# A change to a kernel

A Trainium2 kernel in raw Bass. Each change is traced through the code before it is run; then its result is given, and at the end why.

## The inputs

From the reference program:

~~~python
kernel_name = 'mk_macaron_d1_jaxref_r4_7d5bcb'
_drawn_inputs = setup_inputs
def setup_inputs(seed: int=0):
    np.random.seed(seed)
    _w = jnp.asarray
    def _L0_attn_setup():
        import jax, jax.numpy as jnp
        import numpy as np
        LOCAL_RADIUS = 127
        TOKENS_PER_BLOCK = 16
        NEG = -1000000000.0
        def _concat_3_blocks(x):
            p = jnp.pad(x, [(0, 0), (1, 1), (0, 0), (0, 0), (0, 0)])
            return jnp.concatenate([p[:, :-2], p[:, 1:-1], p[:, 2:]], axis=2)
        def _softmax_with_extra_logit(x, axis=-1):
            m = jnp.maximum(jax.lax.stop_gradient(x.max(axis, keepdims=True)), 0)
            unnorm = jnp.exp(x - m)
            denom = unnorm.sum(axis, keepdims=True) + jnp.exp(-m)
            return unnorm / denom
        key = jax.random.key(seed)
        ks = jax.random.split(key, 5)
        B, L, D, H, dh = (2, 1024, 256, 16, 64)
        return {'x': jax.random.normal(ks[0], (B, L, D), jnp.float32), 'Wq': jax.random.normal(ks[1], (D, H, dh), jnp.float32) * 0.02, 'Wk': jax.random.normal(ks[2], (D, H, dh), jnp.float32) * 0.02, 'Wv': jax.random.normal(ks[3], (D, H, dh), jnp.float32) * 0.02, 'Wo': jax.random.normal(ks[4], (H, dh, D), jnp.float32) * 0.02}
    _L0_attn_in = _L0_attn_setup()
    def _L0_ffn_setup():
        import jax, jax.numpy as jnp
        import numpy as np
        EPS = 1e-08
        def _ternary_linear(x, w):
            alpha = jnp.mean(jnp.abs(w))
            w_t = jnp.sign(w) * (jnp.abs(w) > 0.5 * alpha).astype(w.dtype)
            w_q = w + jax.lax.stop_gradient(w_t - w)
            d = x.shape[-1]
            rms = jnp.sqrt(jnp.sum(x * x, axis=-1, keepdims=True)) / jnp.sqrt(jnp.asarray(d, x.dtype))
            x_norm = x / (rms + EPS)
            return jnp.einsum('bsd,fd->bsf', x_norm, w_q)
        key = jax.random.key(seed)
        k1, k2, k3 = jax.random.split(key, 3)
        d_model, d_ff = (256, 1024)
        B, S = (4, 1024)
        x = jax.random.normal(k1, (B, S, d_model), dtype=jnp.float32)
        w_up = jax.random.normal(k2, (d_ff, d_model), dtype=jnp.float32) * 0.02
        w_down = jax.random.normal(k3, (d_model, d_ff), dtype=jnp.float32) * 0.02
        return {'x': x, 'w_up': w_up, 'w_down': w_down}
    _L0_ffn_in = _L0_ffn_setup()
    _d = {'L0_attn_x': _L0_attn_in['x'], 'L0_attn_Wq': _L0_attn_in['Wq'], 'L0_attn_Wk': _L0_attn_in['Wk'], 'L0_attn_Wv': _L0_attn_in['Wv'], 'L0_attn_Wo': _L0_attn_in['Wo'], 'L0_ffn_w_up': _L0_ffn_in['w_up'], 'L0_ffn_w_down': _L0_ffn_in['w_down']}
    _x0 = _d['L0_attn_x']
    _d['L0_attn_x'] = jax.random.normal(jax.random.fold_in(jax.random.key(seed), 1), (4, 2048, 256), dtype=_x0.dtype)
    del _x0
    return _d
def setup_inputs(seed=0):
    import zlib
    import numpy as np
    out = dict(_drawn_inputs(seed))
    spreads = {}
    factors = {'L0_attn_Wq': 2.959, 'L0_attn_Wk': 3.139}
    for name, (base, spread) in spreads.items():
        noise = np.random.default_rng([zlib.crc32(name.encode()), seed]).standard_normal(out[name].shape)
        drawn = base * np.exp(spread * noise) if base else spread * noise
        out[name] = jnp.asarray(drawn.astype(out[name].dtype))
    for name, factor in factors.items():
        out[name] = (out[name] * factor).astype(out[name].dtype)
    return out
~~~

## The kernel

This version passes the check below. Parts that the changes do not touch are left out, as marked.

~~~python
import concourse.bass as bass
import numpy as np
from concourse import mybir
from contextlib import ExitStack
F32 = mybir.dt.float32
F16 = mybir.dt.float16
BF16 = mybir.dt.bfloat16
I32 = mybir.dt.int32
U16 = mybir.dt.uint16
ALU = mybir.AluOpType
ACT = mybir.ActivationFunctionType
AX_X = mybir.AxisListType.X
# ... lines 13 to 15 left out
P = 128
D = 256
KD = D // P
FF = 1024
NF = FF // P
H, DH = 16, 64
HD = H * DH
NPAIR = H // 2
BATCH, SEQ = 4, 2048
NBLK = BATCH * SEQ // P
BLK_PER_BATCH = SEQ // P
TB = 4
TOK = TB * P
NTILE = NBLK // TB
GROUP = 16
GPB = P // GROUP
LN_EPS = 1e-5
RMS_EPS = 1e-8
NEG = -1.0e30
FRONT, BEHIND = 1, 3
HI, LO = 0, 1
INNER, FIRST, LAST = 0, 1, 2
LEFT, SIDE_TILE, OWN, RIGHT = range(4)
PRELOADED = 2
class Persistent:
    def __init__(self, nc, ctx):
        def sb(name, shape, dt):
            return ctx.enter_context(nc.sbuf_tensor(name, shape, dt))
        self.x = sb("x_resident", [P, FRONT + NBLK + BEHIND, D], F32)
        self.w_up = sb("w_up_ternary_T", [P, KD, FF], F16)
        self.w_down = sb("w_down_ternary_T", [P, NF, D], F16)
# ... lines 47 to 52 left out
        self.group16 = sb("group_one_hot", [P, GPB], F16)
# ... lines 54 to 56 left out
    def block(self, n):
        if isinstance(n, int):
            return self.x[:, FRONT + n, :]
        return self.x[:, bass.ds(n + FRONT, 1), :].rearrange("p a d -> p (a d)")
def prepare(nc, w, x_in, wq, wk, wv, wo, w_up, w_down):
    with ExitStack() as ctx:
        def sb(name, shape, dt):
            return ctx.enter_context(nc.sbuf_tensor(name, shape, dt))
        def sem(name):
            return ctx.enter_context(nc.semaphore(name))
# ... lines 67 to 80 left out
        turned = [ctx.enter_context(nc.psum_tensor(f"turned{i}", [P, 4, P], F16)) for i in range(2)]
        up_loaded, down_loaded = sem("up_loaded"), sem("down_loaded")
        raw_loaded = [sem(f"raw_{n}_loaded") for n in "qkvo"]
        x_loaded = sem("first_x_loaded")
# ... lines 85 to 87 left out
        dve_step, tern_ready = sem("dve_step"), sem("tern_ready")
        inv2_ready, high_ready = sem("inv2_ready"), sem("high_ready")
        turn_done, turn_copied = sem("turn_done"), sem("turn_copied")
        block = ctx.enter_context(nc.Block())
        @block.sync
        def _(sp):
            sp.dma_start(raw_up[:], w_up.rearrange("(c p) d -> p c d", p=P)).then_inc(up_loaded, 16)
            sp.dma_start(raw_down[:], w_down.rearrange("(c p) f -> p c f", p=P)).then_inc(down_loaded, 16)
# ... lines 96 to 101 left out
            first = PRELOADED * TB
            sp.dma_start(w.x[:, FRONT:FRONT + first], x_in.rearrange("b (n p) d -> p (b n) d", p=P)[:, 0:first, :]
                         ).then_inc(x_loaded, 16)
            sp.wait_ge(x_loaded, 16)
        @block.gpsimd
        def _(pool):
            for t in (w.ident32, w.ident16, w.mask):
                nc.gpsimd.memset(t[:], 0.0).then_inc(pool_step, 1)
            nc.gpsimd.memset(w.group16[:], 1.0).then_inc(pool_step, 1)
# ... lines 111 to 114 left out
            nc.gpsimd.affine_select(out=w.group16[:], in_=w.group16[:], compare_op=ALU.is_ge, fill=0.0,
                                    base=0, pattern=[[-GROUP, GPB]], channel_multiplier=1).then_inc(pool_step, 1)
            pool.wait_ge(pool_step, 5)
            nc.gpsimd.affine_select(out=w.group16[:], in_=w.group16[:], compare_op=ALU.is_ge, fill=0.0,
                                    base=GROUP - 1, pattern=[[GROUP, GPB]],
# ... lines 120 to 129 left out
        def _(dve):
            steps = [0]
            def step(ins):
                steps[0] += 1
                ins.then_inc(dve_step, 1)
                dve.wait_ge(dve_step, steps[0])
            nc.vector.memset(w.x[:, 0, :], 0.0)
            nc.vector.memset(w.x[:, FRONT + NBLK:, :], 0.0)
            nc.vector.memset(w.g[:, :, :, BATCH * P:], 0.0)
            dve.wait_ge(up_loaded, 16)
            nc.vector.tensor_reduce(absum[:, 0:1], raw_up[:], AX_XY, ALU.add,
                                    apply_absolute_value=True).then_inc(absum_ready, 1)
            dve.wait_ge(down_loaded, 16)
            nc.vector.tensor_reduce(absum[:, 1:2], raw_down[:], AX_XY, ALU.add,
                                    apply_absolute_value=True).then_inc(absum_ready, 1)
            dve.wait_ge(absum_everywhere, 1)
            nc.vector.tensor_scalar(thr[:], absum_all[:], 1.0 / (FF * D), 0.5, ALU.mult, ALU.mult).then_inc(dve_step, 1)
            step(nc.vector.tensor_scalar(neg_thr[:], absum_all[:], 1.0 / (FF * D), -0.5, ALU.mult, ALU.mult))
            steps[0] += 1
            dve.wait_ge(dve_step, steps[0])
            for n, (src, dst) in enumerate(((raw_up, tern_up), (raw_down, tern_down))):
                flat_in = src[:].rearrange("p a b -> p (a b)")
                flat_out = dst[:].rearrange("p a b -> p (a b)")
                step(nc.vector.tensor_scalar(positive[:], flat_in, neg_thr[:, n:n + 1], None, ALU.is_lt))
                nc.vector.scalar_tensor_tensor(out=flat_out, in0=flat_in, scalar=thr[:, n:n + 1], in1=positive[:],
                                               op0=ALU.is_gt, op1=ALU.subtract).then_inc(tern_ready, 1)
                dve.wait_ge(tern_ready, n + 1)
            for n in range(4):
                dve.wait_ge(raw_loaded[n], 16)
                nc.vector.tensor_reduce(wmax[:, n:n + 1], raw[n][:], AX_X, ALU.max,
                                        apply_absolute_value=True).then_inc(wmax_ready, 1)
            dve.wait_ge(wmax_everywhere, 1)
            step(nc.vector.tensor_scalar(wmax[:], wmax_all[:], 2.0 ** -30, None, ALU.max))
            step(nc.vector.tensor_scalar(pow2[:].bitcast(I32), wmax[:].bitcast(I32), 0x7F800000, None, ALU.bitwise_and))
            nc.vector.tensor_scalar(inv2[:].bitcast(I32), pow2[:].bitcast(I32), -1, 0x7F000000,
                                    ALU.mult, ALU.add).then_inc(inv2_ready, 1)
            dve.wait_ge(inv2_ready, 1)
            step(nc.vector.scalar_tensor_tensor(out=w.qk_scale[:], in0=pow2[:, 0:1], scalar=DH ** -0.5,
                                                in1=pow2[:, 1:2], op0=ALU.mult, op1=ALU.mult))
            nc.vector.tensor_scalar(w.neg_qk_scale[:], w.qk_scale[:], -1.0, None, ALU.mult)
            nc.vector.tensor_tensor(w.vo_scale[:], pow2[:, 2:3], pow2[:, 3:4], ALU.mult)
            for n, dst in enumerate([*w.wqkv, w.wo]):
                flat = dst[:].rearrange("p s a b -> p s (a b)")
                dve.wait_ge(high_ready, n + 1)
                nc.vector.scalar_tensor_tensor(out=flat[:, LO], in0=raw[n][:], scalar=inv2[:, n:n + 1],
                                               in1=flat[:, HI], op0=ALU.mult, op1=ALU.subtract)
        @block.tensor
        def _(pe):
            pe.wait_ge(consts_ready, 7)
            for n in range(8):
                pe.wait_ge(tern_ready, 1 + n // 4)
                if n >= 2:
                    pe.wait_ge(turn_copied, n - 1)
                for j in range(4):
                    m = (4 * n + j) % 16
                    if n < 4:
                        k, f = divmod(m, NF)
                        src = tern_up[:, f, k * P:(k + 1) * P]
                    else:
                        f, k = divmod(m, KD)
                        src = tern_down[:, k, f * P:(f + 1) * P]
                    last = nc.tensor.transpose(turned[n % 2][:, j, :], src, w.ident16[:])
                last.then_inc(turn_done, 1)
        @block.scalar
        def _(act):
            up = w.w_up[:].rearrange("p k f -> p (k f)")
            down = w.w_down[:].rearrange("p f d -> p (f d)")
            for n in range(8):
                act.wait_ge(turn_done, n + 1)
                dst = (up if n < 4 else down)[:, (n % 4) * 512:(n % 4 + 1) * 512]
                nc.scalar.activation(dst, turned[n % 2][:].rearrange("p a b -> p (a b)"),
                                     ACT.Copy).then_inc(turn_copied, 1)
            act.wait_ge(inv2_ready, 1)
            for n, dst in enumerate([*w.wqkv, w.wo]):
                nc.scalar.activation(dst[:, HI].rearrange("p a b -> p (a b)"), raw[n][:], ACT.Copy,
                                     scale=inv2[:, n:n + 1]).then_inc(high_ready, 1)
# ... lines 206 to 211 stand in the diff
        def psum(name, shape, dt=F32):
            return ctx.enter_context(nc.psum_tensor(f"{name}_{tag}", shape, dt))
        def sem(name):
            return ctx.enter_context(nc.semaphore(f"{name}_{tag}"))
        stats = sb("stats", [P, TB, 6], F32)
        mv = sb("mean_var", [P, TB, 2], F32)
        pow_in = sb("pow_in", [P, 2, TB], F32)
        pow_exp = sb("pow_exp", [P, 3, TB], F32)
        pow_out = sb("pow_out", [P, 2, TB], F32)
# ... lines 221 to 234 stand in the diff
        stats2 = sb("stats2", [P, TB, 6], F32)
# ... lines 236 to 580 stand in the diff
    FIRST_ORDER = [SK1, V1, Q0, XTR, Q1, SV1, K0, YT1, K1, OUTP, YT0, V0]
    LAST_ORDER = [V1, Q0, XTR, Q1, K0, YT1, K1, SK0, OUTP, YT0, V0, SV0]
    SIDE_LAST, RIGHT_FIRST, OWN_FIRST = ORDERS = ((LEFT, OWN, RIGHT, SIDE_TILE), (RIGHT, LEFT, OWN, SIDE_TILE),
                                                  (OWN, RIGHT, LEFT, SIDE_TILE))
    MASK_OF = {SIDE_LAST: 0, RIGHT_FIRST: 4, OWN_FIRST: 3}
    PIECES = [[(V1, 0)], [(V1, 1)], [(Q0, 0)], [(Q0, 1)], [(XTR, 0), (Q1, 0)], [(Q1, 1)], [(K0, 0)], [(K0, 1), (YT1, 0)],
              [(K1, 0)], [(K1, 1)], [(OUTP, 0)], [(OUTP, 1)], [(OUTP, 2)], [(OUTP, 3)],
              [(YT0, 0), (V0, 0)], [(V0, 1)]]
    XTR_SLOT = 4
    FIRST_SIDE = {0: SK1, 5: SV1}
    LAST_SIDE = {9: SK0, 15: SV0}
    TURNS = (XTR, YT1, YT0)
    KEYS, QUERIES, VALUES = (K0, K1, SK0, SK1), (Q0, Q1), (V0, V1, SV0, SV1)
    SECOND = (K1, Q1, V1, SK1, SV1, YT1)
    N_PIECES = {k: 1 if k in TURNS else 4 if k == OUTP else 2 for k in range(14)}
    NI = len(PLAIN)
    RING = 4
    SIDE = RING
    U = RING * H
    ROUNDS = BLK_PER_BATCH // RING
    STATS_SLOT, NORM_SLOT = 12, 14
    SCORE_AHEAD, EXP_AHEAD, SPLIT_AHEAD, TURN_AHEAD, PV_LAG = 4, 3, 2, 1, 3
    NBUF = 4
    NPARTS = 6
    CLEARED = 1 + NBUF + NPARTS + 1 + 3
# ... lines 606 to 608 left out
    PRE_ORDER = [kind for kind, _ in PRE]
    PRE_ITEMS = len(PRE)
    with ExitStack() as ctx:
        def sb(name, shape, dt):
            return ctx.enter_context(nc.sbuf_tensor(name, shape, dt))
        def psum(name, shape, dt=F32):
            return ctx.enter_context(nc.psum_tensor(name, shape, dt))
        def sem(name):
            return ctx.enter_context(nc.semaphore(name))
        stats = sb("b_stats", [P, 6], F32)
        mv = sb("b_mean_var", [P, 2], F32)
        var_eps = sb("b_var_eps", [P, 1], F32)
        minus_half = sb("b_minus_half", [P, 1], F32)
        rstd = sb("b_rstd", [P, 1], F32)
        xn = sb("b_x_normed", [P, D], F32)
        xt = [sb(f"b_xT{n}", [P, KD, 2, P], F16) for n in range(2)]
        qs = sb("q_parts", [P, 2, 2, HD], F16)
        kr = sb("k_parts", [P, RING + 1, 2, HD], F16)
        vr = sb("v_parts", [P, RING + 1, 2, HD], F16)
        probs = [sb(f"probs{n}", [P, 4 * P], F32) for n in range(NBUF)]
        parts_of = [sb(f"probs_split{n}", [P, 2, 4 * P], F16) for n in range(NPARTS)]
        pt = [sb(f"probsT{n}", [P, 2 * 4, P], F16) for n in range(NPARTS)]
# ... lines 631 to 636 left out
        yt = sb("yT_parts", [P, 2, NPAIR, P], F16)
        score_ps = [psum(f"score_ps{n}", [P, 4 * P]) for n in range(NBUF)]
        y_ps = [psum(f"y_ps{n}", [P, HD // 2]) for n in range(2)]
        item_ps = [psum(f"item_ps{n}", [P, 4 * P]) for n in range(2)]
        class Events:
            def __init__(self, name, ahead=0):
                self.sem, self.ahead = sem(name), ahead
            def wait(self, eng, n):
                eng.wait_ge(self.sem, n + 1 + self.ahead)
# ... lines 646 to 651 left out
        turned = [sem(f"turned_back{n}") for n in range(NPARTS)]
# ... lines 653 to 658 left out
        dve_step, cleared, half_set = sem("b_dve_step"), sem("b_cleared"), sem("half_set")
        y_cleared = sem("y_cleared")
        block = ctx.enter_context(nc.Block())
        class At:
# ... lines 663 to 686 left out
            def before(self, j):
                return self.items + sum(len(o) for o in self.orders[:j])
            def place(self, j, kind):
# ... lines 690 to 695 left out
                before = sum(n >= len(prefix) for n in banked) if j >= 0 else -1
# ... lines 697 to 714 left out
        def finished(at, j, h):
            side = side_item(at, j, h)
# ... lines 717 to 744 left out
        def mask_of(at, v):
            cols = columns(place_of(at, v))
            first = MASK_OF[order_of(at, v)] * P
            return w.mask[:, first + cols.start:first + cols.stop]
        def tiles_of(at, v):
            j, place = v // H, place_of(at, v)
            slots = {LEFT: (j - 1) % RING, SIDE_TILE: SIDE, OWN: j % RING, RIGHT: (j + 1) % RING}
            tiles = [(t, slots[key]) for t, key in enumerate(order_of(at, v))]
# ... lines 753 to 762 left out
        def half(v):
            return (v % H) // (H // 2)
        @block.sync
        def _(sp):
            def turn_probs(at, v):
                plo_done.wait(sp, at.heads + v)
                pv_done.wait(sp, at.heads + v - NPARTS)
                sp.dma_start_transpose(pt[ring(at, v)][:, turned_tiles(at, v)], flat(at, v)).then_inc(turned[ring(at, v)], 16)
# ... lines 771 to 773 left out
            sp.wait_ge(cleared, CLEARED)
            for n in range(NPARTS):
                sp.dma_start_transpose(pt[n][:], parts_of[n][:].rearrange("p s n -> p (s n)")).then_inc(turned[n], 16)
                sp.wait_ge(turned[n], 16)
# ... lines 778 to 781 left out
            for v in range(TURN_AHEAD - NPARTS, TURN_AHEAD):
                sp.wait_ge(turned[ring(end, v)], turn_count(end, v))
        @block.gpsimd
        def _(pool):
            nc.gpsimd.memset(minus_half[:], -0.5).then_inc(half_set, 1)
            pool.wait_ge(half_set, 1)
            def inverse_deviation(n):
                pool.wait_ge(var_done, n + 1)
                nc.gpsimd.tensor_tensor(rstd[:], var_eps[:], minus_half[:], ALU.pow).then_inc(rstd_done, 1)
            def split_low(at, v):
                cols = columns(place_of(at, v))
                pool.wait_ge(phi_done[v % 4], at.quarters + v // 4 + 1)
                nc.gpsimd.tensor_tensor(parts_of[ring(at, v)][:, LO, low_columns(place_of(at, v))], probs[v % NBUF][:, cols],
                                        parts_of[ring(at, v)][:, HI, cols], ALU.subtract).then_inc(plo_done.sem, 1)
# ... lines 796 to 810 left out
            pool.sem_inc(plo_done.sem, NBUF)
# ... lines 812 to 816 left out
        def _(pe):
            def parts(out, left, right, tiles, n):
                for k in tiles:
                    for m, (a, b) in enumerate(((HI, HI), (HI, LO), (LO, HI))):
                        last = nc.tensor.matmul(out, left(k, a), right(k, b), start=(k == 0 and m == 0),
# ... lines 822 to 825 left out
            def project(kind, bank, source, pieces=(0, 1)):
                c = int(kind in SECOND)
                if kind not in VALUES:
                    wt = w.wqkv[1 if kind in KEYS else 0]
                    for r in range(4):
                        if r // 2 in pieces:
                            cols = slice((4 * c + r) * P, (4 * c + r + 1) * P)
                            last = parts(bank[:, r * P:(r + 1) * P], lambda k, s: wt[:, s, k, cols], source,
                                         range(KD), KD)
                else:
                    cols = slice(512 * c, 512 * c + 512)
                    last = parts(bank[:], source, lambda k, s: w.wqkv[2][:, s, k, cols], pieces, KD)
                if 1 in pieces:
                    last.then_inc(item_done, 1)
            def turn_x(bank, n):
                pe.wait_ge(xn_done, n + 1)
                for k in range(KD):
                    last = nc.tensor.transpose(bank[:, k * P:(k + 1) * P], xn[:, k * P:(k + 1) * P], w.ident32[:])
                last.then_inc(item_done, 1)
            def turn_y(h, e):
                bank = y_ps[h]
                y_done.wait(pe, e)
                for r in range(4):
                    last = nc.tensor.transpose(bank[:, r * P:(r + 1) * P], y[:, r * P:(r + 1) * P], w.ident32[:])
                last.then_inc(item_done, 1)
            def project_out(bank, turned_y, pieces=(0, 1, 2, 3)):
# ... lines 852 to 856 left out
                if 3 in pieces:
                    last.then_inc(item_done, 1)
# ... lines 859 to 887 left out
            def values(at, v):
                j, h = divmod(v, H)
                if h == 0:
                    pe.wait_ge(lo_done, at.before(j))
                if h == H // 2:
                    pe.wait_ge(lo_done, at.item(j, YT1) + 1)
                pe.wait_ge(turned[ring(at, v)], turn_count(at, v))
# ... lines 895 to 901 left out
                last.then_inc(pv_done.sem, 1)
# ... lines 903 to 962 left out
            pe.sem_inc(pv_done.sem, NPARTS + 1 - PV_LAG)
# ... lines 964 to 1192 left out
~~~

## The check

Each version is built for the chip and then run in the instruction-level simulator with its race detector on. The run must end, and the outputs must be finite and agree with the reference within bounds. A version can fail by a data race, a semaphore race, a deadlock, NaN or inf, wrong values, a read of memory that it has not written, or a refusal by the build. The simulator fills memory that was never written with NaN and refuses most reads of bytes that still belong to an earlier tile.

## Change 1, to the kernel above

~~~diff
--- before.py
+++ after.py
@@ -206,6 +206,7 @@
 def ffn_phase(nc, w, x_in=None, out=None):
     first = x_in is not None
     tag = "a" if first else "c"
+    LAG, RING_H = 3, 4
     with ExitStack() as ctx:
         def sb(name, shape, dt):
             return ctx.enter_context(nc.sbuf_tensor(f"{name}_{tag}", shape, dt))
@@ -221,14 +222,13 @@
         rms_eps = sb("rms_eps", [P, TB], F32)
         rms = sb("rms", [P, TB], F32)
         in_scale = sb("in_scale", [P, TB], F32)
-        xn = sb("x_normed", [P, TB, D], F32)
-        xt = [[sb(f"xT{s}{b}", [P, KD, TOK], F16) for b in range(2)] for s in "hl"]
-        h = sb("h", [P, NF, TOK], F32)
-        hs = [[sb(f"h{s}{b}", [P, NF, TOK], F16) for b in range(2)] for s in "hl"]
-        hsq = sb("h_squared", [P, TOK, NF + 1], F32)
-        sqsum = sb("squares_over_tiles", [P, TOK], F32)
-        ones = sb("ones", [P, P], F32)
-        ms = sb("mean_square", [P, TB], F32)
+        xn = [sb(f"x_normed{b}", [P, 2, D], F32) for b in range(2)]
+        xt = [[sb(f"xT{s}{b}", [P, KD, 2 * P], F16) for b in range(2)] for s in "hl"]
+        h = [sb(f"h{b}", [P, FF], F32) for b in range(2)]
+        h_parts = [[sb(f"h{s}{b}", [P, FF], F16) for b in range(RING_H)] for s in "hl"]
+        hT = [[sb(f"hT{s}{b}", [P, NF, P], F16) for b in range(RING_H)] for s in "hl"]
+        squares = sb("squares", [P, FF], F32)
+        ms = [sb(f"mean_square{b}", [P, TB], F32) for b in range(2)]
         h_rms = sb("h_rms", [P, TB], F32)
         h_rms_eps = sb("h_rms_eps", [P, TB], F32)
         out_scale = sb("out_scale", [P, TB], F32)
@@ -236,345 +236,285 @@
         mv2 = sb("mean_var2", [P, TB, 2], F32)
         var_eps2 = sb("var_eps2", [P, TB], F32)
         rstd2 = sb("rstd2", [P, TB], F32)
-        xn2 = sb("x_normed2", [P, TB, D], F32)
-        xn2s = [sb(f"x_normed2{s}", [P, TB, D], F16) for s in "hl"]
-        xT_ps = psum("xT_ps", [P, KD, TOK])
-        h_ps = [psum(f"h_ps{b}", [P, TOK]) for b in range(2)]
+        xn2 = [sb(f"x_normed2{b}", [P, 2, D], F32) for b in range(2)]
+        group32 = sb("group_one_hot32", [P, GPB], F32)
+        xT_ps = psum("xT_ps", [P, KD, 2 * P])
+        h_ps = [psum(f"h_ps{b}", [P, FF]) for b in range(2)]
         y_ps = psum("y_ps", [P, TB, D])
-        s_ps = psum("s_ps", [P, TB, P])
         g_ps = psum("g_ps", [P, KD, TB * GPB])
-        x_loaded = [sem(f"x_loaded{b}") for b in range(2)]
-        const_ready = sem("const_ready")
+        x_loaded = [sem(f"x_loaded{b}") for b in range(8)] if first else []
+        const_ready, group_ready = sem("const_ready"), sem("group_ready")
         dve_step = sem("dve_step")
         var_ready, rstd_ready, xn_ready = sem("var_ready"), sem("rstd_ready"), sem("xn_ready")
         turned, xhi_ready, xlo_ready = sem("turned"), sem("xhi_ready"), sem("xlo_ready")
         up_done, gelu_done, hhi_ready, hlo_ready = sem("up_done"), sem("gelu_done"), sem("hhi_ready"), sem("hlo_ready")
-        sq_done, half_summed, sqsum_ready, s_done = sem("sq_done"), sem("half_summed"), sem("sqsum_ready"), sem("s_done")
-        rms_step, h_rms_step = sem("rms_step"), sem("h_rms_step")
-        ms_ready, h_rms_ready, down_done, y_added = sem("ms_ready"), sem("h_rms_ready"), sem("down_done"), sem("y_added")
+        h_turned = [[sem(f"h{s}_turned{b}") for b in range(RING_H)] for s in "hl"]
+        sq_done, rms_step, h_rms_step = sem("sq_done"), sem("rms_step"), sem("h_rms_step")
+        h_rms_ready, down_done, y_added = sem("h_rms_ready"), sem("down_done"), sem("y_added")
         var2_ready, rstd2_ready, xn2_ready = sem("var2_ready"), sem("rstd2_ready"), sem("xn2_ready")
-        xn2hi_ready, xn2lo_ready = sem("xn2hi_ready"), sem("xn2lo_ready")
-        g_done, g_copied, stored = sem("g_done"), sem("g_copied"), sem("stored")
-        passed = sem("passed")
-        def separate(eng):
-            eng.sem_inc(passed, 1)
+        side_done, g_copied, stored = sem("side_done"), sem("g_copied"), sem("stored")
         block = ctx.enter_context(nc.Block())
-        def tiles(eng, step):
-            step(0, 0)
-            step(1, 1)
-            with eng.Fori(1, NTILE // 2 - 1) as pair:
-                step(pair * 2, 0)
-                step(pair * 2 + 1, 1)
-            for t in range(NTILE - 2, NTILE + (2 if first else 1)):
-                step(t, t % 2)
-        def known(t):
-            return isinstance(t, int)
+        STEPS = range(NBLK + (9 if first else 4))
         @block.sync
         def _(sp):
             if first:
                 src = x_in.rearrange("b (n p) d -> p (b n) d", p=P)
-                def load(t, b):
-                    if not known(t) or t >= PRELOADED + 2:
-                        sp.wait_ge(x_loaded[b], (t - b) * 8 - 16)
-                        separate(sp)
-                    dst = w.x[:, FRONT + t * TB:FRONT + (t + 1) * TB, :] if known(t) else w.x[:, bass.ds(t * TB + FRONT, TB), :]
-                    s = src[:, t * TB:(t + 1) * TB, :] if known(t) else src[:, bass.ds(t * TB, TB), :]
-                    sp.dma_start(dst, s).then_inc(x_loaded[b], 16)
-                load(2, 0)
-                load(3, 1)
-                with sp.Fori(2, NTILE // 2) as pair:
-                    load(pair * 2, 0)
-                    load(pair * 2 + 1, 1)
+                def load(n):
+                    sp.dma_start(w.x[:, FRONT + n:FRONT + n + 1, :], src[:, n:n + 1, :]).then_inc(x_loaded[n % 8], 16)
+            def turn_h(n, s, ready):
+                sp.wait_ge(ready, n + 1)
+                if n >= RING_H and s == HI:
+                    sp.wait_ge(down_done, n - RING_H + 1)
+                sp.dma_start_transpose(hT[s][n % RING_H][:], h_parts[s][n % RING_H][:]).then_inc(h_turned[s][n % RING_H], 16)
             if out is not None:
                 dst = out.rearrange("b (n p) d -> p (b n) d", p=P)
-                with sp.Fori(0, NTILE) as t:
-                    sp.wait_ge(y_added, t * TB + TB)
-                    separate(sp)
-                    sp.dma_start(dst[:, bass.ds(t * TB, TB), :],
-                                 w.x[:, bass.ds(t * TB + FRONT, TB), :]).then_inc(stored, 16)
-                sp.wait_ge(stored, 16 * NTILE)
+                def store(n):
+                    sp.wait_ge(y_added, n + 1)
+                    sp.dma_start(dst[:, n:n + 1, :], w.x[:, FRONT + n:FRONT + n + 1, :]).then_inc(stored, 16)
+            ahead = PRELOADED * TB + 4
+            if first:
+                for n in range(PRELOADED * TB, ahead):
+                    load(n)
+            for n in range(NBLK):
+                turn_h(n, HI, hhi_ready)
+                turn_h(n, LO, hlo_ready)
+                if first and n + ahead < NBLK:
+                    load(n + ahead)
+                if out is not None and n >= 6:
+                    store(n - 6)
+            if out is not None:
+                for n in range(NBLK - 6, NBLK):
+                    store(n)
+                sp.wait_ge(stored, 16 * NBLK)
+            for s in (HI, LO):
+                for b in range(RING_H):
+                    sp.wait_ge(h_turned[s][b], 16 * (NBLK // RING_H))
         @block.gpsimd
         def _(pool):
-            nc.gpsimd.memset(ones[:], 1.0).then_inc(const_ready, 1)
             nc.gpsimd.memset(pow_exp[:, 0], -0.5).then_inc(const_ready, 1)
             nc.gpsimd.memset(pow_exp[:, 1:], 0.5).then_inc(const_ready, 1)
-            pool.wait_ge(const_ready, 3)
+            pool.wait_ge(const_ready, 2)
             def rstd(t):
                 pool.wait_ge(var_ready, t + 1)
                 nc.gpsimd.tensor_tensor(pow_out[:], pow_in[:], pow_exp[:, 1:], ALU.pow).then_inc(rms_step, 1)
                 pool.wait_ge(rms_step, 2 * t + 1)
-                separate(pool)
                 nc.gpsimd.tensor_scalar(rms_eps[:], pow_out[:, 0], RMS_EPS, None, ALU.mult).then_inc(rms_step, 1)
                 pool.wait_ge(rms_step, 2 * t + 2)
                 nc.gpsimd.tensor_tensor(rms[:], rms_eps[:], pow_out[:, 1], ALU.add).then_inc(rstd_ready, 1)
-            def h_lo(t, b, c):
-                pool.wait_ge(hhi_ready, t * 4 + c + 1)
-                if not known(t) or t >= 2:
-                    pool.wait_ge(down_done, (t - 1) * TB)
-                f = slice(2 * c, 2 * c + 2)
-                nc.gpsimd.tensor_tensor(hs[LO][b][:, f], h[:, f], hs[HI][b][:, f],
-                                        ALU.subtract).then_inc(hlo_ready, 1)
-            def step(t, b):
-                busy = not known(t) or t < NTILE
-                earlier = first and (not known(t) or t >= 2)
-                if known(t) and t == 0:
-                    if first:
-                        pool.sem_inc(xn2lo_ready, 1)
-                    rstd(0)
-                if earlier:
-                    pool.wait_ge(var2_ready, t - 1)
-                    nc.gpsimd.tensor_tensor(rstd2[:], var_eps2[:], pow_exp[:, 0], ALU.pow).then_inc(rstd2_ready, 1)
-                if not known(t) or t + 1 < NTILE:
+            def hidden_rms(t):
+                pool.wait_ge(sq_done, TB * t + TB)
+                nc.gpsimd.tensor_tensor(h_rms[:], ms[t % 2][:], pow_exp[:, 1], ALU.pow).then_inc(h_rms_step, 1)
+                pool.wait_ge(h_rms_step, t + 1)
+                nc.gpsimd.tensor_scalar(h_rms_eps[:], h_rms[:], 2 * RMS_EPS, None, ALU.add).then_inc(h_rms_ready, 1)
+            def rstd_second(t):
+                pool.wait_ge(var2_ready, t + 1)
+                nc.gpsimd.tensor_tensor(rstd2[:], var_eps2[:], pow_exp[:, 0], ALU.pow).then_inc(rstd2_ready, 1)
+            rstd(0)
+            for t in range(NTILE + 1):
+                if t >= 1:
+                    hidden_rms(t - 1)
+                if t + 1 < NTILE:
                     rstd(t + 1)
-                if busy:
-                    h_lo(t, b, 0)
-                    h_lo(t, b, 1)
-                if not known(t) or 1 <= t <= NTILE:
-                    pool.wait_ge(ms_ready, t)
-                    nc.gpsimd.tensor_tensor(h_rms[:], ms[:], pow_exp[:, 1], ALU.pow).then_inc(h_rms_step, 1)
-                    pool.wait_ge(h_rms_step, t)
-                    separate(pool)
-                    nc.gpsimd.tensor_scalar(h_rms_eps[:], h_rms[:], 2 * RMS_EPS, None, ALU.add).then_inc(h_rms_ready, 1)
-                if earlier:
-                    pool.wait_ge(xn2hi_ready, t - 1)
-                    pool.wait_ge(g_done, t - 1)
-                    nc.gpsimd.tensor_tensor(xn2s[LO][:], xn2[:], xn2s[HI][:], ALU.subtract).then_inc(xn2lo_ready, 1)
-                if busy:
-                    h_lo(t, b, 2)
-                    h_lo(t, b, 3)
-            tiles(pool, step)
+                if first and t >= 1:
+                    rstd_second(t - 1)
         @block.vector
         def _(dve):
-            count = {"base": 0, "n": 0}
+            done = [0]
             def step_of(ins):
-                count["n"] += 1
+                done[0] += 1
                 ins.then_inc(dve_step, 1)
-                dve.wait_ge(dve_step, count["base"] + count["n"])
-            def normalise_begin(t, b):
-                if first and (not known(t) or t >= PRELOADED):
-                    dve.wait_ge(x_loaded[b], (t - b) * 8)
-                    separate(dve)
+                dve.wait_ge(dve_step, done[0])
+            def normalise_begin(t):
+                if first and t >= PRELOADED:
+                    for n in range(TB * t, TB * t + TB):
+                        dve.wait_ge(x_loaded[n % 8], (n // 8) * 16)
                 for c in range(TB):
-                    last = nc.vector.bn_stats(stats[:, c], blk(t, c))
+                    last = nc.vector.bn_stats(stats[:, c], w.block(TB * t + c))
                 step_of(last)
-                separate(dve)
                 for c in range(TB):
                     last = nc.vector.bn_aggr(mv[:, c], stats[:, c])
                 step_of(last)
                 nc.vector.tensor_scalar(pow_in[:, 0], mv[:, :, 1], LN_EPS, None, ALU.add)
                 nc.vector.tensor_scalar(pow_in[:, 1], mv[:, :, 1], 0.0, None, ALU.max).then_inc(var_ready, 1)
-            def blk(t, c):
-                return w.block(t * TB + c)
-            def normalise_end(t):
-                dve.wait_ge(rstd_ready, t + 1)
-                step_of(nc.vector.reciprocal(in_scale[:], rms[:]))
-                if not known(t) or t >= 1:
-                    dve.wait_ge(turned, t * 2)
-                for c in range(TB):
-                    nc.vector.tensor_scalar(xn[:, c], blk(t, c), mv[:, c, 0:1], in_scale[:, c:c + 1],
+            def normalise_end(p):
+                t, half = divmod(p, 2)
+                if half == 0:
+                    dve.wait_ge(rstd_ready, t + 1)
+                    step_of(nc.vector.reciprocal(in_scale[:], rms[:]))
+                if p >= 2:
+                    dve.wait_ge(turned, p - 1)
+                for c in (2 * half, 2 * half + 1):
+                    nc.vector.tensor_scalar(xn[half][:, c % 2], w.block(TB * t + c), mv[:, c, 0:1], in_scale[:, c:c + 1],
                                             ALU.subtract, ALU.mult).then_inc(xn_ready, 1)
-            def x_lo(t, b):
-                for k in range(KD):
-                    dve.wait_ge(xhi_ready, t * 2 + k + 1)
-                    nc.vector.tensor_tensor(xt[LO][b][:, k], xT_ps[:, k], xt[HI][b][:, k],
-                                            ALU.subtract).then_inc(xlo_ready, 1)
-            def sum_first_half(t):
-                dve.wait_ge(sq_done, t * 4 + 2)
-                nc.vector.tensor_reduce(hsq[:, :, NF], hsq[:, :, 0:NF // 2], AX_X, ALU.add).then_inc(half_summed, 1)
-            def sum_second_half(t):
-                dve.wait_ge(sq_done, t * 4 + 4)
-                dve.wait_ge(half_summed, t + 1)
-                if not known(t) or t >= 1:
-                    dve.wait_ge(s_done, t)
-                nc.vector.tensor_reduce(sqsum[:], hsq[:, :, NF // 2:], AX_X, ALU.add).then_inc(sqsum_ready, 1)
-            def mean_square(t):
-                dve.wait_ge(s_done, t + 1)
-                nc.vector.tensor_scalar(ms[:], s_ps[:, :, 0], 4.0 / FF, None, ALU.mult).then_inc(ms_ready, 1)
+            def x_lo(p):
+                dve.wait_ge(xhi_ready, p + 1)
+                nc.vector.tensor_tensor(xt[LO][p % 2][:], xT_ps[:], xt[HI][p % 2][:], ALU.subtract).then_inc(xlo_ready, 1)
+            def h_lo(n):
+                dve.wait_ge(hhi_ready, n + 1)
+                if n >= RING_H:
+                    dve.wait_ge(h_turned[LO][n % RING_H], 16 * (n // RING_H))
+                nc.vector.tensor_tensor(h_parts[LO][n % RING_H][:], h[n % 2][:], h_parts[HI][n % RING_H][:],
+                                        ALU.subtract).then_inc(hlo_ready, 1)
             def output_scale(t):
                 dve.wait_ge(h_rms_ready, t + 1)
+                if t >= 1:
+                    dve.wait_ge(y_added, TB * t)
                 step_of(nc.vector.reciprocal(out_scale[:], h_rms_eps[:]))
-            def add_output(t, pair):
-                dve.wait_ge(down_done, t * TB + 2 * pair + 2)
-                for c in (2 * pair, 2 * pair + 1):
-                    nc.vector.scalar_tensor_tensor(out=blk(t, c), in0=y_ps[:, c], scalar=out_scale[:, c:c + 1],
-                                                   in1=blk(t, c), op0=ALU.mult, op1=ALU.add).then_inc(y_added, 1)
+            def add_output(n):
+                dve.wait_ge(down_done, n // 2 * 2 + 2)
+                nc.vector.scalar_tensor_tensor(out=w.block(n), in0=y_ps[:, n % TB], scalar=out_scale[:, n % TB:n % TB + 1],
+                                               in1=w.block(n), op0=ALU.mult, op1=ALU.add).then_inc(y_added, 1)
             def second_begin(t):
-                dve.wait_ge(y_added, t * TB + TB)
-                separate(dve)
+                dve.wait_ge(y_added, TB * t + TB)
                 for c in range(TB):
-                    last = nc.vector.bn_stats(stats2[:, c], blk(t, c))
+                    last = nc.vector.bn_stats(stats2[:, c], w.block(TB * t + c))
                 step_of(last)
-                separate(dve)
                 for c in range(TB):
                     last = nc.vector.bn_aggr(mv2[:, c], stats2[:, c])
                 step_of(last)
                 nc.vector.tensor_scalar(var_eps2[:], mv2[:, :, 1], LN_EPS, None, ALU.add).then_inc(var2_ready, 1)
-            def second_end(t):
-                dve.wait_ge(rstd2_ready, t + 1)
-                dve.wait_ge(xn2lo_ready, t + 1)
-                for c in range(TB):
-                    nc.vector.tensor_scalar(xn2[:, c], blk(t, c), mv2[:, c, 0:1], rstd2[:, c:c + 1],
+            def second_end(p):
+                t, half = divmod(p, 2)
+                if half == 0:
+                    dve.wait_ge(rstd2_ready, t + 1)
+                if p >= 2:
+                    dve.wait_ge(side_done, p - 1)
+                for c in (2 * half, 2 * half + 1):
+                    nc.vector.tensor_scalar(xn2[half][:, c % 2], w.block(TB * t + c), mv2[:, c, 0:1], rstd2[:, c:c + 1],
                                             ALU.subtract, ALU.mult).then_inc(xn2_ready, 1)
-            def g_split(t):
-                dve.wait_ge(g_done, t + 2)
-                at = (slice(t * TB * GPB, (t + 1) * TB * GPB) if known(t) else bass.ds(t * (TB * GPB), TB * GPB))
+            def side_split(t):
+                dve.wait_ge(side_done, 2 * t + 2)
+                at = slice(t * TB * GPB, (t + 1) * TB * GPB)
                 step_of(nc.vector.tensor_copy(w.g[:, :, HI, at], g_ps[:]))
                 nc.vector.tensor_tensor(w.g[:, :, LO, at], g_ps[:], w.g[:, :, HI, at],
                                         ALU.subtract).then_inc(g_copied, 1)
-            def step(t, b):
-                busy = not known(t) or t < NTILE
-                more = not known(t) or t + 1 < NTILE
-                behind = not known(t) or 1 <= t <= NTILE
-                earlier = first and (not known(t) or t >= 2)
-                if known(t) and t == 0:
-                    if first:
-                        dve.sem_inc(g_copied, 1)
-                    normalise_begin(0, 0)
-                    normalise_end(0)
-                    x_lo(0, 0)
-                if behind and not more:
-                    sum_second_half(t - 1)
-                if earlier:
-                    second_begin(t - 2)
-                if more:
-                    normalise_begin(t + 1, 1 - b)
-                if behind and more:
-                    sum_second_half(t - 1)
-                if earlier:
-                    second_end(t - 2)
-                if more:
-                    normalise_end(t + 1)
-                if behind:
-                    mean_square(t - 1)
-                if busy:
-                    sum_first_half(t)
-                if behind:
-                    output_scale(t - 1)
-                    add_output(t - 1, 0)
-                if more:
-                    x_lo(t + 1, 1 - b)
-                if behind:
-                    add_output(t - 1, 1)
-                if earlier:
-                    g_split(t - 2)
-            per_round = 2 * (7 if first else 4)
-            step(0, 0)
-            step(1, 1)
-            before = count["n"]
-            with dve.Fori(1, NTILE // 2 - 1) as pair:
-                count["base"], count["n"] = (pair - 1) * per_round + before, 0
-                step(pair * 2, 0)
-                step(pair * 2 + 1, 1)
-                assert count["n"] == per_round
-            count["base"], count["n"] = before + per_round * (NTILE // 2 - 2), 0
-            for t in range(NTILE - 2, NTILE + (2 if first else 1)):
-                step(t, t % 2)
+            nc.vector.tensor_copy(group32[:], w.group16[:]).then_inc(group_ready, 1)
+            normalise_begin(0)
+            normalise_end(0)
+            normalise_end(1)
+            x_lo(0)
+            for n in STEPS:
+                t, i = divmod(n, TB)
+                more = t + 1 < NTILE
+                behind = 1 <= t <= NTILE
+                earlier = first and 2 <= t < NTILE + 2
+                if i == 0:
+                    if more:
+                        normalise_begin(t + 1)
+                    if t < NTILE:
+                        x_lo(2 * t + 1)
+                    if first and t >= 3:
+                        side_split(t - 3)
+                if i == 1:
+                    if behind:
+                        output_scale(t - 1)
+                        add_output(TB * (t - 1))
+                        add_output(TB * (t - 1) + 1)
+                    if more:
+                        normalise_end(2 * (t + 1))
+                    if earlier:
+                        second_end(2 * (t - 2))
+                if i == 2:
+                    if more:
+                        normalise_end(2 * (t + 1) + 1)
+                    if earlier:
+                        second_end(2 * (t - 2) + 1)
+                if i == 3:
+                    if behind:
+                        add_output(TB * (t - 1) + 2)
+                        add_output(TB * (t - 1) + 3)
+                    if more:
+                        x_lo(2 * (t + 1))
+                    if first and behind:
+                        second_begin(t - 1)
+                if n < NBLK:
+                    h_lo(n)
         @block.tensor
         def _(pe):
-            def turn(t):
-                for k in range(KD):
-                    if not known(t) or t >= 1:
-                        pe.wait_ge(xlo_ready, t * 2)
-                    for c in range(TB):
-                        pe.wait_ge(xn_ready, t * TB + c + 1)
-                        last = nc.tensor.transpose(xT_ps[:, k, c * P:(c + 1) * P], xn[:, c, k * P:(k + 1) * P],
+            def turn(p):
+                if p >= 1:
+                    pe.wait_ge(xlo_ready, p)
+                for c in range(2):
+                    pe.wait_ge(xn_ready, 2 * p + c + 1)
+                    for k in range(KD):
+                        last = nc.tensor.transpose(xT_ps[:, k, c * P:(c + 1) * P], xn[p % 2][:, c, k * P:(k + 1) * P],
                                                    w.ident32[:])
-                    last.then_inc(turned, 1)
-            def up(t, b, pair):
-                if pair == 0:
-                    pe.wait_ge(xlo_ready, t * 2 + 2)
-                for f in (2 * pair, 2 * pair + 1):
-                    if not (known(t) and t == 0 and f < 2):
-                        pe.wait_ge(gelu_done, t * NF + f - 1)
-                    n = 0
+                last.then_inc(turned, 1)
+            def up(n):
+                pe.wait_ge(xlo_ready, n // 2 + 1)
+                if n >= 2:
+                    pe.wait_ge(gelu_done, n - 1)
+                tok = slice((n % 2) * P, (n % 2) * P + P)
+                for half in range(2):
+                    f = slice(half * (FF // 2), (half + 1) * (FF // 2))
                     for k in range(KD):
                         for s in (HI, LO):
-                            last = nc.tensor.matmul(h_ps[f % 2][:], w.w_up[:, k, f * P:(f + 1) * P], xt[s][b][:, k],
-                                                    start=(n == 0), stop=(n == 2 * KD - 1))
-                            n += 1
-                    last.then_inc(up_done, 1)
-            def square_sums(t):
-                pe.wait_ge(sqsum_ready, t + 1)
-                if not known(t) or t >= 1:
-                    pe.wait_ge(ms_ready, t)
-                for c in range(TB):
-                    last = nc.tensor.matmul(s_ps[:, c], sqsum[:, c * P:(c + 1) * P], ones[:], start=True, stop=True)
-                last.then_inc(s_done, 1)
-            def down(t, b, c):
-                if not known(t) or t >= 1:
-                    pe.wait_ge(y_added, t * TB - TB + (2 if c < 2 else 4))
-                n = 0
-                for f in range(NF):
-                    if c == 0 and f % 2 == 0:
-                        pe.wait_ge(hlo_ready, t * 4 + f // 2 + 1)
-                    for s in (HI, LO):
-                        last = nc.tensor.matmul(y_ps[:, c], hs[s][b][:, f, c * P:(c + 1) * P], w.w_down[:, f],
-                                                start=(n == 0), stop=(n == 2 * NF - 1))
-                        n += 1
+                            last = nc.tensor.matmul(h_ps[n % 2][:, f], xt[s][(n // 2) % 2][:, k, tok], w.w_up[:, k, f],
+                                                    start=(k == 0 and s == HI), stop=(k == KD - 1 and s == LO))
+                last.then_inc(up_done, 1)
+            def down(n):
+                if n >= TB:
+                    pe.wait_ge(y_added, n // 2 * 2 - TB + 2)
+                for s in (HI, LO):
+                    pe.wait_ge(h_turned[s][n % RING_H], 16 * (n // RING_H + 1))
+                    for f in range(NF):
+                        last = nc.tensor.matmul(y_ps[:, n % TB], hT[s][n % RING_H][:, f], w.w_down[:, f],
+                                                start=(s == HI and f == 0), stop=(s == LO and f == NF - 1))
                 last.then_inc(down_done, 1)
-            def side(t):
-                pe.wait_ge(xn2lo_ready, t + 2)
-                pe.wait_ge(g_copied, t + 1)
+            def side(p):
+                t, half = divmod(p, 2)
+                pe.wait_ge(xn2_ready, 2 * p + 2)
+                if half == 0 and t >= 1:
+                    pe.wait_ge(g_copied, t)
                 for k in range(KD):
-                    for c in range(TB):
-                        for s in (HI, LO):
-                            last = nc.tensor.matmul(g_ps[:, k, c * GPB:(c + 1) * GPB],
-                                                    xn2s[s][:, c, k * P:(k + 1) * P], w.group16[:],
-                                                    start=(s == HI), stop=(s == LO))
-                last.then_inc(g_done, 1)
-            def step(t, b):
-                if known(t) and t == 0:
-                    if first:
-                        pe.sem_inc(g_done, 1)
-                    pe.wait_ge(const_ready, 1)
-                    turn(0)
-                for pair in range(4):
-                    if not known(t) or t < NTILE:
-                        up(t, b, pair)
-                    if not known(t) or 1 <= t <= NTILE:
-                        if pair == 2:
-                            square_sums(t - 1)
-                        down(t - 1, 1 - b, pair)
-                    if pair == 2 and (not known(t) or t + 1 < NTILE):
-                        turn(t + 1)
-                if first and (not known(t) or t >= 2):
-                    side(t - 2)
-            tiles(pe, step)
+                    for c in (2 * half, 2 * half + 1):
+                        last = nc.tensor.matmul(g_ps[:, k, c * GPB:(c + 1) * GPB], xn2[half][:, c % 2, k * P:(k + 1) * P],
+                                                group32[:], start=True, stop=True)
+                last.then_inc(side_done, 1)
+            pe.wait_ge(group_ready, 1)
+            turn(0)
+            for n in STEPS:
+                t, i = divmod(n, TB)
+                if n < NBLK:
+                    up(n)
+                if n == 0:
+                    turn(1)
+                if 0 <= n - LAG < NBLK:
+                    down(n - LAG)
+                if i >= 2 and t + 1 < NTILE:
+                    turn(2 * (t + 1) + i - 2)
+                if first and i >= 2 and 2 <= t < NTILE + 2:
+                    side(2 * (t - 2) + i - 2)
         @block.scalar
         def _(act):
-            def x_hi(t, b):
-                for k in range(KD):
-                    act.wait_ge(turned, t * 2 + k + 1)
-                    if not known(t) or t >= 2:
-                        act.wait_ge(up_done, (t - 1) * NF)
-                    nc.scalar.activation(xt[HI][b][:, k], xT_ps[:, k], ACT.Copy).then_inc(xhi_ready, 1)
-            def hidden(t, b, pair):
-                for f in (2 * pair, 2 * pair + 1):
-                    act.wait_ge(up_done, t * NF + f + 1)
-                    if not known(t) or t >= 1:
-                        act.wait_ge(hlo_ready, t * 4 - 4 + pair + 1)
-                    nc.scalar.activation(h[:, f], h_ps[f % 2][:], ACT.Gelu).then_inc(gelu_done, 1)
-                both = slice(2 * pair, 2 * pair + 2)
-                act.wait_ge(gelu_done, t * NF + 2 * pair + 2)
-                if not known(t) or t >= 2:
-                    act.wait_ge(down_done, (t - 1) * TB)
-                nc.scalar.activation(hs[HI][b][:, both], h[:, both], ACT.Copy).then_inc(hhi_ready, 1)
-                if not known(t) or t >= 1:
-                    act.wait_ge(half_summed if pair < 2 else sqsum_ready, t)
-                nc.scalar.activation(hsq[:, :, both].rearrange("p n f -> p f n"), h[:, both], ACT.Square).then_inc(sq_done, 1)
-            def step(t, b):
-                if known(t) and t == 0:
-                    x_hi(0, 0)
-                for pair in range(4):
-                    if pair == 3 and (not known(t) or t + 1 < NTILE):
-                        x_hi(t + 1, 1 - b)
-                    if not known(t) or t < NTILE:
-                        hidden(t, b, pair)
-                    if pair == 1 and first and (not known(t) or t >= 2):
-                        act.wait_ge(xn2_ready, (t - 1) * TB)
-                        act.wait_ge(g_done, t - 1)
-                        nc.scalar.activation(xn2s[HI][:], xn2[:], ACT.Copy).then_inc(xn2hi_ready, 1)
-            tiles(act, step)
+            def x_hi(p):
+                act.wait_ge(turned, p + 1)
+                if p >= 2:
+                    act.wait_ge(up_done, 2 * p - 2)
+                nc.scalar.activation(xt[HI][p % 2][:], xT_ps[:], ACT.Copy).then_inc(xhi_ready, 1)
+            def hidden(n):
+                act.wait_ge(up_done, n + 1)
+                if n >= 2:
+                    act.wait_ge(hlo_ready, n - 1)
+                nc.scalar.activation(h[n % 2][:], h_ps[n % 2][:], ACT.Gelu).then_inc(gelu_done, 1)
+                act.wait_ge(gelu_done, n + 1)
+                if n >= RING_H:
+                    act.wait_ge(h_turned[HI][n % RING_H], 16 * (n // RING_H))
+                nc.scalar.activation(h_parts[HI][n % RING_H][:], h[n % 2][:], ACT.Copy).then_inc(hhi_ready, 1)
+                t, c = divmod(n, TB)
+                if n >= 1:
+                    act.wait_ge(sq_done, n)
+                nc.scalar.activation(squares[:], h[n % 2][:], ACT.Square, scale=2.0 * FF ** -0.5,
+                                     accum_out=ms[t % 2][:, c:c + 1]).then_inc(sq_done, 1)
+            x_hi(0)
+            for n in STEPS:
+                t, i = divmod(n, TB)
+                if n < NBLK:
+                    hidden(n)
+                if n == 0:
+                    x_hi(1)
+                if i >= 2 and t + 1 < NTILE:
+                    x_hi(2 * (t + 1) + i - 2)
 def attention_phase(nc, w):
     V1, Q0, XTR, Q1, K0, YT1, K1, OUTP, YT0, V0 = PLAIN = range(10)
     SK0, SK1, SV0, SV1 = range(10, 14)
~~~

### Trace

1. The hunks, in order.
 - Hunk 1 adds `LAG, RING_H = 3, 4`.
 - Hunk 2 replaces the SBUF buffers. `xn`, `h` and `ms` become two-deep, `h_parts` and `hT` become rings of four, and `squares` is new. `hsq`, `sqsum` and `ones` go.
 - Hunk 3 makes `xn2` two-deep and adds `group32`. It reshapes `xT_ps` and `h_ps`, drops `s_ps`, adds `x_loaded[8]`, `h_turned[2][4]`, `side_done` and `group_ready`, and drops `separate` and the device loops. The hidden layer now comes out token-major, is turned by SP's DMA transpose and feeds `down`. The sum of squares moves to ACT's `accum_out`, and the side sum becomes an fp32 matmul.

2. Space. In PSUM, `xT_ps` is 2·256·4 = 2048 B (one bank), `h_ps` is two of 4096 B (four banks), `y_ps` is 4096 B (two) and `g_ps` is 256 B (one). That makes exactly eight banks, and each matmul output stays in one bank: `up` writes 512 fp32, `down` 256. In SBUF the old large buffers (`h` 16384, `hs` 32768, `hsq` 18432) give way to `h` 8192, `h_parts` 16384, `hT` 16384 and `squares` 4096, so use shrinks.

3. Layouts. `up` has stationary `xt[...][:, k, tok]` (d by token) and moving `w.w_up[:, k, f]` (d by 512), so it gives token by ff. `hT` [P, 8, P] from [P, 1024] F16 has the same shapes as the attention warm-up `dma_start_transpose(pt[n][:], parts_of[n]...)`. `down` then multiplies ff-by-token with `w.w_down[:, f]`, giving token by D. `side` is token-by-d times `group32` [P, 8], so `g_ps[:, k, c*8:...]` is right. All dtypes match within each matmul, and fp32 operands were already used for `s_ps`.

4. Scale. The old mean square was 4/1024 times the sum. Now `scale=2.0 * FF ** -0.5` is 1/16, squared 4/1024. The pow and `2 * RMS_EPS` are kept. The accumulator sums along the free dimension for the instruction's elements; nothing printed asks for a cleared `ms`. Whether it starts afresh for each instruction is not settled by a printed line; the ordinary meaning is a sum for that instruction.

5. Accumulation bits. Could a `start` clear another open group in a bank? `down(n)` runs its 16 matmuls without a break, `up` finishes each half before the next, and each `side` matmul is a whole group. The Trainium skill's PSUM page says the clear covers a bank's bits, not data, so finished groups keep their sums.

6. PSUM collisions.
 - `y_ps` blocks 0,1 share a bank and 2,3 the other. `add_output(0)` waits for `down_done` 2, and `add_output(2)` for 4. `down(4)` and `down(5)` wait for `y_added` 2, `down(6)` for 4.
 - `xT_ps`: `x_lo(p)` waits for `xhi_ready` p+1 and `turn(p)` for `xlo_ready` p, so PE, ACT and DVE alternate.
 - `h_ps[n%2]`: `up(n)` waits for `gelu_done` n-1, which is block n-2.
 - `g_ps`: `side(2t)` waits for `g_copied` t, and the split waits for `side_done` 2t+2.

7. Hidden ring. ACT's copy for n=4 waits for `h_turned[HI][0]` 16, so the transpose of block 0 has read its source. `h_lo(4)` waits for the LO one. `gelu(n)` waits for `hlo_ready` n-1, which covers DVE's reads of `h[n%2]` and of the older HI part. SP rewrites `hT` slot 0 at n=4 after `down_done` 1; the LO transpose lacks its own wait but follows that wait in SP's stream. Final counts are 16·16 = 256, which SP awaits.

8. Transposes. Can two streams corrupt each other? All here come from SP, one stream by the skill's definition, and the block's end awaits them. One semaphore per kind and slot, with the next transpose held behind `down_done`, keeps two increments from mixing.

9. Loads. `x_loaded[0]` serves load 8 and load 16. Can load 16 help meet the wait for 16? SP issues load 16 after `turn_h(4, LO)`, which needs `hlo_ready` 5. DVE's `normalise_begin(2)`, at n=4, waits on loads 8..11 before `h_lo(4)`. So the older wait has passed. Load 20 at n=8 meets load 12 the same way behind `normalise_begin(3)`. In general load n+12 follows the wait for n+4.

10. Small statistics.
 - `ms[t%2]` is rewritten at block 4t+8. ACT there waits for `h_lo(4t+6)`, which follows `output_scale(t)`, which waited for `h_rms_ready` t+1, so Pool's read is over.
 - `h_rms_eps` for t needs `sq_done` 4t+4; ACT block 4t+3 waited for `h_lo(4t+1)`, after the reciprocal of t-1.
 - `pow_in` for t+1 follows `normalise_end(2t)`, which waited for Pool.
 - `var_eps2` and `mv2` for t-1 are written at i=3, after `second_end` of t-2 at i=1 and 2 on DVE, the first of which waited for `rstd2_ready`.
 - Dropped `separate` calls only raised `passed`, on which nothing printed waits. The waits beside them remain, except the one in SP's `load`, whose order is traced in step 9.

11. Deadlock, first trips. PE: `turn(0)`, `up(0)`, `turn(1)`. `turn(1)` needs `xlo_ready` 1, given before DVE's loop. DVE n=0: `x_lo(1)` needs ACT's `x_hi(1)`, which follows `hidden(0)`, needing only `up(0)`. PE `up(2)` needs `xlo_ready` 2: given. n=2: `turn(2)` needs `normalise_end(2)` from DVE n=1. n=3: `turn(3)` needs `x_lo(2)` at DVE n=3, which needs `x_hi(2)` after ACT block 2. `down(0)` needs SP's turns of block 0 only.

12. Middle trip. DVE n=5 needs `h_rms_ready` 1 (`sq_done` 4) and `down_done` 2 from PE n=4. PE n=7: `down(4)` needs `y_added` 2 from DVE n=5, and `turn(5)` needs `x_lo(4)` at DVE n=7, itself behind `down_done` 4 of PE n=6. PE n=10 `side(0)` needs `second_end(0)` of DVE n=9; Pool's `rstd_second(0)` needs DVE n=7. DVE n=12 `side_split(0)` needs `side_done` 2 of PE n=11, whose inputs are from DVE n=9 and 10. Each dependence goes to an earlier place.

13. Last trips. Phase a has 73 steps: `down(63)` at n=66, adds 62 and 63 at n=67, `side(31)` at n=71, `side_split(15)` at n=72. Phase c has 68 steps and ends with DVE's adds at n=67. SP's `store(n - 6)` at n=8 needs `y_added` 3 from DVE n=7, which does not need turn 9. The tail stores 58..63, total 64·16.

14. First writes. `group32` is written from `w.group16`, made in `prepare`, and PE waits for `group_ready` 1. `pow_exp` gets two memsets and Pool waits for 2. The 1.0 `ones` has no reader left. `xn` and `xn2` reuse wait for `turned` p-1 and `side_done` p-1.

15. No fault stands. The riskiest new access is SP's transpose into `hT`, closed by `sp.wait_ge(down_done, n - RING_H + 1)`; the remaining doubt is `accum_out`'s start value and same-engine ordering in the detector. The forecast is a pass.

Verdict before the run: it passes the check (chance of passing: 85 in 100).

### Result

The version passed the check. It also gave the right result on a Trainium2 chip.

## Why change 1 passed

A near version failed with a data race:

~~~text
PsumBankConflict: PSUM bank conflict (core 0): DVE READ(y_ps_a) and the earlier PE WRITE(y_ps_a) both use PSUM bank 5, partitions 0-31, and nothing orders them: the earlier instruction is PE instruction #120 and engine DVE is only synchronized with PE instructions through #104.
Prior Instruction I-2109 :  PE Matmult out=[dt.float32@y_ps_a_set+256:[[1024, 128], [1, 256]]] in=[dt.float16@w_down_ternary_T_set+1792:[[2048, 128], [1, 256]], dt.float16@hTl1_a_set+896:[[1024, 128], [1, 128]]] start_tensor_calc=False stop_tensor_calc=True tile_size=(128, 128) tile_position=(0, 0)  update:S[down_done_a]++1
[cut]
~~~

From that version to this one:

~~~diff
--- before.py
+++ after.py
@@ -358,7 +358,9 @@
             def output_scale(t):
                 dve.wait_ge(h_rms_ready, t + 1)
+                if t >= 1:
+                    dve.wait_ge(y_added, TB * t)
                 step_of(nc.vector.reciprocal(out_scale[:], h_rms_eps[:]))
             def add_output(n):
-                dve.wait_ge(down_done, n + 1)
+                dve.wait_ge(down_done, n // 2 * 2 + 2)
                 nc.vector.scalar_tensor_tensor(out=w.block(n), in0=y_ps[:, n % TB], scalar=out_scale[:, n % TB:n % TB + 1],
                                                in1=w.block(n), op0=ALU.mult, op1=ALU.add).then_inc(y_added, 1)
@@ -414,6 +416,4 @@
                         second_end(2 * (t - 2))
                 if i == 2:
-                    if behind:
-                        add_output(TB * (t - 1) + 2)
                     if more:
                         normalise_end(2 * (t + 1) + 1)
@@ -422,4 +422,5 @@
                 if i == 3:
                     if behind:
+                        add_output(TB * (t - 1) + 2)
                         add_output(TB * (t - 1) + 3)
                     if more:
@@ -454,5 +455,5 @@
             def down(n):
                 if n >= TB:
-                    pe.wait_ge(y_added, n - TB + 1)
+                    pe.wait_ge(y_added, n // 2 * 2 - TB + 2)
                 for s in (HI, LO):
                     pe.wait_ge(h_turned[s][n % RING_H], 16 * (n // RING_H + 1))
~~~

The weak place is `y_ps`, shaped `[P, TB, D]` in F32. One block takes 1024 bytes, so blocks 0 and 1 share a 2 KiB bank, and so do 2 and 3. DVE must not read one block while PE is still writing its neighbour. The rule is the Trainium skill's PSUM page: two engines may not be in the same bank and quadrant at once, even at different columns. The message applies it as `PsumBankConflict`.

`dve.wait_ge(down_done, n // 2 * 2 + 2)` holds both adds of a pair until both blocks are complete. In return `pe.wait_ge(y_added, n // 2 * 2 - TB + 2)` keeps PE out of the bank until both have been read.

The near version had `dve.wait_ge(down_done, n + 1)`. Its message shows a PE write at `y_ps_a_set+256`, the second block of a bank, with `hTl1` and `stop_tensor_calc=True`: the last matmul of a `down` with n % 4 = 1, likely `down(1)`. The DVE read is then likely `add_output(0)`. DVE was ordered only through #104, 16 instructions earlier, likely about the end of `up(4)`, which it had reached through `h_lo(4)`. The reverse wait, `n - TB + 1`, left the mirrored conflict open; not run alone.

The trace in hindsight. The forecast was right. Step 6 decided it: it paired blocks 0,1 and 2,3 by bank and recounted both waits (`down_done` 2 and 4; `y_added` 2, 2 and 4 for `down(4)`, `down(5)`, `down(6)`).



Step 4 left the start value of `accum_out` open on a guess. The simulator pass, and the right result on the chip, settle that doubt for this kernel. Step 15's other doubt, same-engine ordering in the detector, is settled by the pass of the check. Step 15 ranked the transpose into `hT` as riskiest, while the near version broke at the shared `y_ps` bank that step 6 had closed.

To carry over. When a PSUM tile packs several blocks into one 2 KiB bank and a change pipelines their writes and reads, check that the waits in both directions count whole banks rather than single blocks.
